# A change to a kernel

A Trainium2 kernel in Tile for eight cores. Each change is traced through the code before it is run; then its result is given, and at the end why.

## The inputs

From the reference program:

~~~python
kernel_name = 'mk_prb_d1_jaxref_r4_7d77a6'
~~~

The reference program's inputs, by name, type and shape, before any split over the cores:

~~~text
L0_attn_queries: bfloat16 [4, 1024, 256]
L0_attn_Wq: bfloat16 [256, 1024]
L0_attn_Wkv: bfloat16 [256, 2048]
L0_attn_Wout: bfloat16 [1024, 256]
L0_attn_bout: bfloat16 [256]
L0_ffn_w_gate: bfloat16 [704, 256]
L0_ffn_w_up: bfloat16 [704, 256]
L0_ffn_w_down: bfloat16 [256, 704]
~~~

## The kernel

This version passes the check below. Parts that the changes do not touch are left out, as marked.

~~~python
import numpy as np
from concourse import bass, mybir
from concourse.libnrt import (
    PhysicalAddress,
    get_dma_mask_from_physical,
    logical_to_physical_core_id,
)
from concourse.masks import make_identity
BF = mybir.dt.bfloat16
F32 = mybir.dt.float32
ALU = mybir.AluOpType
ACT = mybir.ActivationFunctionType
AX = mybir.AxisListType
ENG = mybir.EngineType
NTOK = 1024
HALF = 512
NP = 4
NKT = 8
RN22 = float(2.0**22)
SIXTH = float((1.0 + 2.0**-21) / 6.0)
GUARD_MID = float(127 << 23)
GUARD_DEV = float(96 << 23)
T0 = 16.9
ORDER = (
    117, 118, 110, 1, 6, 132, 112, 97, 4, 10, 17, 46, 125, 43, 2, 33, 12, 61, 45, 25, 26, 27, 28, 47, 135, 126,
    21, 22, 23, 24, 122, 19, 7, 9, 0, 5, 87, 3, 44, 111, 73, 15, 119, 8, 18, 14, 35, 36, 37, 38, 39, 40, 41, 42,
    29, 76, 11, 13, 98, 89, 16, 140, 141, 75, 85, 78, 50, 51, 52, 53, 31, 20, 91, 34, 48, 49, 32, 99, 65, 66, 67,
    68, 62, 60, 116, 104, 113, 54, 55, 56, 57, 64, 30, 100, 101, 102, 103, 138, 139, 114, 115, 120, 121, 133, 134,
    58, 63, 106, 107, 108, 109, 129, 80, 59, 79, 74, 130, 131, 69, 70, 71, 72, 86, 92, 123, 124, 77, 81, 82, 83,
    84, 105, 93, 94, 95, 96, 127, 128, 136, 137, 88, 90
)
DUE = (
    ((0, 1, 4, 5, 6, 7), -43.5),
    ((20, 21, 22, 25, 26, 27), -4.5),
    ((46, 47, 48), 11.5),
    ((55, 56, 57, 60, 61, 62), 1.0),
    ((63, 64, 65, 66, 67, 68, 71), -30.0),
    ((73, 74, 75, 76, 77, 78, 79, 80, 83), -0.5),
    ((98, 99, 100), -4.5),
    ((104, 105, 106, 109, 110, 111), -53.5),
    ((132, 133, 134, 135, 136, 137, 140), 56.5),
    ((143, 144, 145), -20.0),
    ((148, 149, 150), -12.5),
    ((151, 152, 153, 154, 155, 156, 157, 158, 161), 15.0),
    ((180, 181, 182, 183, 184, 185, 188), 3.5),
    ((193, 194, 195), 117.5),
    ((213, 214, 215, 216, 217, 218, 221), 74.0),
    ((224, 225, 226), -40.5),
    ((241, 242, 243, 244, 245, 246, 249), -25.0),
    ((252, 253, 254), -29.0),
    ((312,), 87.0),
)
ON = (
)
def input_shard_spec():
    return {
        "L0_attn_queries": (("core_a", "core_b"), None, None),
        "L0_ffn_w_gate": (("core_a", "core_b", "hbm"), None),
        "L0_ffn_w_up": (("core_a", "core_b", "hbm"), None),
        "L0_ffn_w_down": (("core_a", "core_b", "hbm"), None),
    }
def _rope_tables():
    inv = 1.0 / 10000.0 ** (np.arange(0, 32, 2, dtype=np.float32) / np.float32(32))
    ang = np.arange(NTOK, dtype=np.float32)[:, None] * inv[None, :].astype(np.float32)
    cos, sin = np.cos(ang).astype(np.float32), np.sin(ang).astype(np.float32)
    c = np.ones((64, NTOK), np.float32)
    s = np.zeros((64, NTOK), np.float32)
    c[0:32:2], c[1:32:2] = cos.T, cos.T
    s[0:32:2], s[1:32:2] = -sin.T, sin.T
    tab = np.stack([np.concatenate([c, c]), np.concatenate([s, s])], axis=1)
    return tab
class Op:
    def __init__(self, eng, cost, fn, deps=(), bg=None, lat=0.2, ring=None):
        self.eng, self.cost, self.fn, self.deps, self.bg, self.lat, self.ring = eng, cost, fn, list(deps), bg, lat, ring
        self.costs = eng if isinstance(eng, dict) else {"DVE": cost, "ACT": cost - 0.1} if eng == "any" else {eng: cost}
        self.end = None
        self.after = []
        self.readers = []
class Planner:
    def __init__(self, t0, rings):
        self.t = {e: t0 for e in ("PE", "DVE", "ACT", "Pool", "SP")}
        self.rings = {k: [[] for _ in range(n)] for k, n in rings.items()}
        self.fill, self.smm, self.pend = [], [], []
    def add(self, *a, **k):
        op = Op(*a, **k)
        (self.smm if op.ring == "s" else self.fill if op.eng == "PE" else self.pend).append(op)
        return op
    def ready(self, op, eng):
        t = self.t[eng]
        for d in op.deps:
            if d.end is None:
                return None
            t = max(t, d.end + (d.lat if d.eng_used != eng or eng != "PE" else 0))
        if op.ring:
            for d in self.rings[op.ring][0]:
                if d.end is None:
                    return None
                t = max(t, d.end + 0.1)
        if any(d.end is None for d in op.after):
            return None
        return t
    def emit(self, op, eng, start):
        if op.ring:
            r = self.rings[op.ring]
            r.pop(0)
            r.append(op.readers)
        op.eng_used = eng
        op.end = start + op.costs[eng]
        self.t[eng] = op.end
        op.fn(eng)
    def pick(self, eng):
        best = None
        bgs = None
        for op in self.pend:
# ... lines 115 to 119 left out
            if len(op.costs) > 1:
                t += 0.25 if eng == "ACT" else op.costs[eng] - min(op.costs.values())
            if op.bg is None:
                if best is None or t < best[0]:
                    best = (t, op)
            else:
                key = (max(t, self.t[eng] + 0.05), op.bg)
                if bgs is None or key < bgs[0]:
                    bgs = (key, op, t)
# ... lines 129 to 131 left out
    def pick_pe(self):
        c = None
        for i, op in enumerate(self.fill[: self.window]):
            t = self.ready(op, "PE")
            if t is not None and (c is None or t + self.skip * i < c[2]):
                c = (t, op, t + self.skip * i)
        if self.smm:
            t = self.ready(self.smm[0], "PE")
            if t is not None and (c is None or t <= c[0] + self.s_bias):
                return t, self.smm[0]
        return c and c[:2]
    def run(self):
        while self.fill or self.smm or self.pend:
            c = []
            p = self.pick_pe()
            if p:
                c.append((p[0], 1, "PE", p[1]))
            for i, e in enumerate(("DVE", "ACT", "Pool", "SP")):
                p = self.pick(e)
                if p:
                    c.append((p[0], 2 + i, e, p[1]))
            t, _, eng, op = min(c, key=lambda x: x[:2])
            if self.smm and op is self.smm[0]:
                self.smm.remove(op)
                self.emit(op, eng, t + (0 if self.last_s else 0.2))
                self.last_s = True
            else:
                (self.fill if eng == "PE" else self.pend).remove(op)
                if eng == "PE":
                    self.last_s = False
                self.emit(op, eng, t)
def kernel(tc, ins, outs):
# ... lines 164 to 175 left out
    with ExitStack() as es:
# ... lines 177 to 182 left out
        dram = es.enter_context(tc.tile_pool(name="dram", bufs=1, space=bass.MemoryType.DRAM))
        psS = es.enter_context(tc.psum_pool(name="psS", bufs=3))
        psM = es.enter_context(tc.psum_pool(name="psM", bufs=2))
        xt = const.tile([128, 8, 256], BF, name="xt")
        wq = const.tile([128, 2, 512], BF, name="wq")
        wk = const.tile([128, 2, 512], BF, name="wk")
        wv = const.tile([128, 2, 512], BF, name="wv")
        tab = const.tile([128, 2, NTOK], BF, name="tab")
        wf = const.tile([128, 3, 176], BF, name="wf")
        bo = const.tile([128, 256], BF, name="bo")
        wo = const.tile([128, 2, 4, 256], BF, name="wo")
        def load_x(eng, t, n, sel):
            eng.dma_start(
                out=xt[:, t : t + n, :],
                in_=x_in[0, bass.ds(sel * HALF + (t % 4) * 128, n * 128), :].rearrange("(t p) d -> p t d", p=128),
            )
        wcols = lambda w, o: w[:, bass.ds(hh * 512 + o, 512)].rearrange("(c p) n -> p c n", p=128)
        with tc.manual_schedule(engines={ENG.SP, ENG.Activation}):
            eps = const.tile([128, 1], F32, name="eps")
            nc.vector.memset(eps[:], 1e-5)
            zeros = const.tile([128, 512], BF, name="zeros")
# ... lines 204 to 206 left out
            warm = const.tile([128, 1], F32, name="warm")
# ... lines 208 to 213 left out
            nc.sync.dma_start(out=tab[:, :, 512:1024], in_=table[:, :, bass.ds(hh * HALF, HALF)])
            for i, w in enumerate((wg_in, wu_in, wd_in)):
                nc.sync.dma_start(out=wf[:, i, :], in_=w[:, :].flatten().rearrange("(p f) -> p f", p=128))
            nc.sync.dma_start(out=bo[:], in_=bo_in[None, :].broadcast_to((128, 256)))
            nc.sync.dma_start(out=wo[:, 0], in_=wo_in[bass.ds(hh * 512, 512), :].rearrange("(c p) n -> p c n", p=128))
            nc.sync.dma_start(out=wo[:, 1], in_=wo_in[bass.ds(oth * 512, 512), :].rearrange("(c p) n -> p c n", p=128))
        ident = const.tile([128, 128], BF, name="ident")
        make_identity(nc, ident[:])
        V = const.tile([128, NKT, 8, 65], BF, name="V")
        nc.gpsimd.memset(V[:, :, :, 64:65], 1.0)
        ones = const.tile([128, 1], BF, name="ones")
        nc.gpsimd.memset(ones[:], 1.0)
        fin = [const.tile([128, w], BF, name=f"fin{b}") for b, w in enumerate((512, 256, 260))]
        every = [const.tile([128, 8, w], BF, name=f"every{b}") for b, w in enumerate((512, 256))]
        last = [const.tile([64, 8, 260], BF, name=f"last{i}") for i in range(2)]
        nc.gpsimd.memset(fin[2][:, 256:260], 0.0)
        wqs = const.tile([128, 2, 128], BF, name="wqs")
        wks = const.tile([128, 2, 128], BF, name="wks")
        def swap_cols(eng, dst, src):
            a, b_ = (t.rearrange("p c (n two) -> p c n two", two=2) for t in (src, dst))
            for j in range(2):
                eng.tensor_copy(out=b_[:, :, :, j], in_=a[:, :, :, 1 - j])
        swap_cols(nc.gpsimd, wks[:], wk[:, :, 0:128])
        swap_cols(nc.gpsimd, wqs[:], wq[:, :, 0:128])
        mv = const.tile([128, 8, 2], F32, name="mv")
        rstd = const.tile([128, 8], F32, name="rstd")
        nb = const.tile([128, 8], F32, name="nb")
        xn = const.tile([128, 8, 256], BF, name="xn")
        xnT = const.tile([128, 2, NTOK], BF, name="xnT")
        def ln_stats(ts):
            sts = []
            for t in ts:
                sts.append(small.tile([128, 6], F32, name=f"st{t % 4}"))
                nc.vector.bn_stats(out=sts[-1][:], in_=xt[:, t, :])
            for t, st in zip(ts, sts):
                nc.vector.bn_aggr(out=mv[:, t, :], in_=st[:])
        def ln_rstd(b, neg):
            bs = slice(b * 4, b * 4 + 4)
            sd = small.tile([128, 4], F32, name="sd")
            nc.scalar.activation(out=sd[:], in_=mv[:, bs, 1], func=ACT.Sqrt, bias=eps[:])
            nc.vector.reciprocal(out=rstd[:, bs], in_=sd[:])
            if neg:
                nc.vector.scalar_tensor_tensor(out=nb[:, bs], in0=mv[:, bs, 0], scalar=-1.0, in1=rstd[:, bs], op0=ALU.mult, op1=ALU.mult)
        def ln_xn(t, eng):
            if eng is nc.scalar:
                nc.scalar.activation(out=xn[:, t, :], in_=xt[:, t, :], func=ACT.Identity, scale=rstd[:, t : t + 1], bias=nb[:, t : t + 1])
            else:
                eng.tensor_scalar(
                    out=xn[:, t, :], in0=xt[:, t, :], scalar1=mv[:, t, 0:1], scalar2=rstd[:, t : t + 1],
                    op0=ALU.subtract, op1=ALU.mult,
                )
        def job_xT(tp, act):
            ps = psM.tile([128, 2, 2, 128], BF, name="m", tag="m")
            for i in range(2):
                for c in range(2):
                    nc.tensor.transpose(out=ps[:, c, i, :], in_=xn[:, tp * 2 + i, c * 128 : c * 128 + 128], identity=ident[:])
            (nc.scalar.copy if act else nc.vector.tensor_copy)(
                out=xnT[:, :, tp * 256 : tp * 256 + 256], in_=ps[:].rearrange("p c i q -> p c (i q)")
            )
        pl = Planner(T0, {"m": 2, "s": 3})
        pl.window, pl.s_bias, pl.skip, pl.last_s = 57, -0.05, 0.01, False
        add = pl.add
        E = {"DVE": nc.vector, "ACT": nc.scalar, "Pool": nc.gpsimd, "SP": nc.sync}
        def copy(eng, out, in_):
            (nc.scalar.copy if eng == "ACT" else nc.vector.tensor_copy)(out=out, in_=in_)
        def mtile(shape, dt):
            return psM.tile(shape, dt, name="m", tag="m")
        QT = const.tile([128, NP, NTOK], BF, name="QT")
        KT = const.tile([128, NP, NTOK], BF, name="KT")
        done = {}
        def proj(ps, w, sl):
            for c in range(2):
                nc.tensor.matmul(ps, lhsT=w[:, c, :], rhs=xnT[:, c, sl], start=c == 0, stop=c == 1)
        def qk0(name, w, ws, dst, qb, deps):
            sl = slice(qb * 512, qb * 512 + 512)
            d = {}
            def mm(i, m):
                def f(_):
                    d["ps", i] = mtile([128, 512], F32)
                    proj(d["ps", i][:], m, sl)
                return f
            def t1(_):
                d["t1"] = rope.tile([128, 512], BF, name="t1")
                nc.vector.tensor_tensor(out=d["t1"][:], in0=d["ps", 0][:], in1=tab[:, 0, sl], op=ALU.mult)
            def ev(eng):
                d["t2"] = rope.tile([128, 512], BF, name="t2")
                copy(eng, d["t2"][:], d["ps", 1][:])
            def t2(_):
                nc.vector.tensor_tensor(out=d["t2"][:], in0=d["t2"][:], in1=tab[:, 1, sl], op=ALU.mult)
            def ad(_):
                nc.vector.tensor_tensor(out=dst[:, 0, sl], in0=d["t1"][:], in1=d["t2"][:], op=ALU.add)
            a = add("PE", 0.5, mm(0, w[:, :, 0:128]), deps, ring="m")
            b_ = add("PE", 0.5, mm(1, ws), deps, ring="m")
            o1 = add("DVE", 0.6, t1, [a])
            o2 = add("ACT", 0.48, ev, [b_])
            a.readers, b_.readers = [o1], [o2]
            o3 = add("DVE", 0.34, t2, [o2])
            done[name, 0, qb] = add("DVE", 0.34, ad, [o1, o3])
        def qk(name, w, dst, p, qb, due):
            sl = slice(qb * 512, qb * 512 + 512)
            d = {}
            def mm(_):
                d["ps"] = mtile([128, 512], F32)
                proj(d["ps"][:], w[:, :, p * 128 : p * 128 + 128], sl)
            def ev(eng):
                d["raw"] = rope.tile([128, 512], BF, name="raw")
                copy(eng, d["raw"][:], d["ps"][:])
            def sw(_):
                d["sw"] = rope.tile([128, 512], BF, name="sw")
                r2, s2 = (t[:].rearrange("(n two) f -> n two f", two=2) for t in (d["raw"], d["sw"]))
                for j in range(2):
                    nc.sync.dma_start(out=s2[:, j, :], in_=r2[:, 1 - j, :])
            def t1(eng):
                E[eng].tensor_tensor(out=dst[:, p, sl], in0=d["raw"][:], in1=tab[:, 0, sl], op=ALU.mult)
            def t2(eng):
                E[eng].tensor_tensor(out=d["sw"][:], in0=d["sw"][:], in1=tab[:, 1, sl], op=ALU.mult)
            def ad(eng):
                E[eng].tensor_tensor(out=dst[:, p, sl], in0=dst[:, p, sl], in1=d["sw"][:], op=ALU.add)
            a = add("PE", 0.5, mm, [xTop[2 * qb], xTop[2 * qb + 1]], ring="m")
            e = add("any", 0.58, ev, [a] + ringdep("rope"))
            a.readers = [e]
            dm = add("SP", 0.8, sw, [e], lat=2.3)
            o1 = add({"DVE": 0.34, "Pool": 1.11}, 0, t1, [e], bg=due)
            o2 = add({"DVE": 0.34, "Pool": 1.11}, 0, t2, [dm], bg=due)
            o3 = add({"DVE": 0.34, "Pool": 1.11}, 0, ad, [o1, o2], bg=due)
            used("rope", [o3])
            done[name, p, qb] = o3
        rings = {"rope": [[]] * 4}
        def ringdep(k):
            return list(rings[k][0])
        def used(k, ops):
            rings[k] = rings[k][1:] + [ops]
        def v(kt):
            d = {}
            def mm(_):
                d["ps"] = mtile([128, 512], F32)
                for c in range(2):
                    nc.tensor.matmul(d["ps"][:], lhsT=xnT[:, c, kt * 128 : kt * 128 + 128], rhs=wv[:, c, :], start=c == 0, stop=c == 1)
            def ev(eng):
                copy(eng, V[:, kt, :, 0:64], d["ps"][:].rearrange("p (h d) -> p h d", d=64))
            a = add("PE", 0.5, mm, [xTop[kt // 2]], ring="m")
            a.readers = [add("any", 0.58, ev, [a])]
            done["V", kt] = a.readers[0]
        def xT(tp):
            d = {}
            def mm(_):
                d["ps"] = mtile([128, 2, 2, 128], BF)
                for i in range(2):
                    for c in range(2):
                        nc.tensor.transpose(out=d["ps"][:, c, i, :], in_=xn[:, tp * 2 + i, c * 128 : c * 128 + 128], identity=ident[:])
            def ev(eng):
                copy(eng, xnT[:, :, tp * 256 : tp * 256 + 256], d["ps"][:].rearrange("p c i q -> p c (i q)"))
            a = add("PE", 0.3, mm, [xnop[tp * 2], xnop[tp * 2 + 1]], ring="m")
            xTop[tp] = add("any", 0.4, ev, [a])
            a.readers = [xTop[tp]]
        def quant(src, dst, n, deps, due):
            nb_ = n // 16
            P = 128
            d = {}
            blk = lambda a: a.rearrange("p (b k) -> p b k", k=16)
            rsb = lambda t: t[:].unsqueeze(2).broadcast_to((P, nb_, 16))
            def f1(_):
                d["am"] = small.tile([P, nb_], F32, name="q_am")
                nc.vector.tensor_reduce(out=d["am"][:], in_=blk(src()), axis=AX.X, op=ALU.max, apply_absolute_value=True)
            def f2(_):
                d["sc"] = small.tile([P, nb_], F32, name="q_sc")
                nc.vector.tensor_scalar(out=d["sc"][:], in0=d["am"][:], scalar1=SIXTH, scalar2=1e-12, op0=ALU.mult, op1=ALU.max)
            def f3(_):
                d["rs"] = small.tile([P, nb_], F32, name="q_rs")
                nc.vector.reciprocal(out=d["rs"][:], in_=d["sc"][:])
            def f4(eng):
                d["v"] = ffn.tile([P, n], F32, name="q_v")
                E[eng].tensor_tensor(out=blk(d["v"][:]), in0=blk(src()), in1=rsb(d["rs"]), op=ALU.mult)
            def f5(eng):
                d["c"] = ffn.tile([P, n], F32, name="q_c")
                if eng == "ACT":
                    nc.scalar.activation(out=d["c"][:], in_=d["v"][:], func=ACT.Abs)
                    return
                nc.vector.tensor_scalar(
                    out=d["c"][:].bitcast(mybir.dt.int32), in0=d["v"][:].bitcast(mybir.dt.int32), scalar1=0x7FFFFFFF,
                    scalar2=None, op0=ALU.bitwise_and,
                )
            def f6(_):
                nc.vector.tensor_scalar(out=d["c"][:], in0=d["c"][:], scalar1=1.0, scalar2=RN22, op0=ALU.max, op1=ALU.mult)
            def f7(_):
                nc.gpsimd.tensor_tensor(out=d["v"][:], in0=d["v"][:], in1=d["c"][:], op=ALU.add)
            def f8(_):
                nc.gpsimd.tensor_tensor(out=d["v"][:], in0=d["v"][:], in1=d["c"][:], op=ALU.subtract)
            def f9(eng):
                E[eng].tensor_tensor(out=blk(dst()), in0=blk(d["v"][:]), in1=rsb(d["sc"]), op=ALU.mult)
            m = n / 1000.0
            o = add("DVE", 0.05 + 1.08 * m, f1, deps, bg=due)
            o = add("DVE", 0.09, f2, [o], bg=due)
            o = add("DVE", 0.05 + 0.43 * m, f3, [o], bg=due)
            dp = {"DVE": 0.05 + 1.08 * m, "Pool": 2.4 * m}
            o = add(dp, 0, f4, [o] + ringdep("q"), bg=due)
            o = add("DVE", 0.05 + 0.57 * m, f5, [o], bg=due)
            o = add("DVE", 0.05 + 0.57 * m, f6, [o], bg=due)
            o = add("Pool", 2.4 * m, f7, [o])
            o = add("Pool", 2.4 * m, f8, [o])
            o = add(dp, 0, f9, [o], bg=due)
            used("q", [o])
            return o
        rings["q"] = [[]] * 2
        wqd = const.tile([128, 528], BF, name="wqd")
        wdr = dram.tile([3, 22528], BF, name="wdr")
        wrow = const.tile([88, 2, 256], BF, name="wrow")
        wdrow = const.tile([32, 768], BF, name="wdrow")
        nc.gpsimd.memset(wdrow[:, 704:768], 0.0)
        wmine = const.tile([128, 544], BF, name="wmine")
        wall = const.tile([128, 8, 544], BF, name="wall")
        def ffn_weights(deps, due):
            o = quant(lambda: wf[:].rearrange("p a b -> p (a b)"), lambda: wqd[:], 528, deps, due)
            d = {}
            def bounce(_):
                nc.sync.dma_start(out=wdr[:, :].rearrange("a (p f) -> p a f", p=128), in_=wqd[:].rearrange("p (a f) -> p a f", a=3))
                nc.sync.dma_start(out=wrow[:], in_=wdr[0:2, :].rearrange("a (p f) -> p a f", p=88))
                nc.sync.dma_start(out=wdrow[:, 0:704], in_=wdr[2, :].rearrange("(p f) -> p f", p=32))
            def mm(_):
                ps = d["ps"] = mtile([128, 1024], BF)
                for i in range(2):
                    for c in range(2):
                        o_ = (i * 2 + c) * 88
                        nc.tensor.transpose(out=ps[:, o_ : o_ + 88], in_=wrow[:, i, c * 128 : c * 128 + 128], identity=ident[0:88, 0:88])
                for c in range(6):
                    o_ = 352 + c * 32
                    nc.tensor.transpose(out=ps[:, o_ : o_ + 32], in_=wdrow[:, c * 128 : c * 128 + 128], identity=ident[0:32, 0:32])
            def ev(eng):
                copy(eng, wmine[:], d["ps"][:, 0:544])
            def send(_):
                with tc.collective(replica_groups=groups, shared_outs=[wall[:]], sems=1) as cc:
                    (recv,) = cc.sems
                    inc = cc.remote_dma_broadcast_einops(wall[:], wmine[:], remote_sem=recv, repeat="R p f -> S p R f")
                    cc.wait_inc(recv, inc, acquire=[wall[:]])
            o = add("SP", 0.3, bounce, [o], lat=5.5)
            done["wrow"] = o
            def finish():
                a = add("PE", 0.5, mm, [done["wrow"]], ring="m")
                e = add("any", 0.5, ev, [a])
                a.readers = [e]
                done["wall"] = add("Pool", 0.3, send, [e], lat=5.0)
            return finish
        blocks = [(p, o, n) for o, n in ((0, 512), (512, 256), (768, 128), (896, 128)) for p in range(NP)]
        OTX = const.tile([128, NP * 512 + 32], BF, name="OTX")
        ORX = const.tile([128, NP * 512 + 32], BF, name="ORX")
        split = lambda t: t[:, 0 : NP * 512].rearrange("p (a q) -> p a q", a=NP)
        RC = [const.tile([128, 32], F32, name=f"RC{q}") for q in range(2)]
        nc.gpsimd.memset(RC[1][:], 1.0)
        OT = [split(OTX), const.tile([128, NP, 512], BF, name="OT1")]
        OR = split(ORX)
        PT, On, pvop, exps = {}, {}, {}, {"all": []}
        pt_tile, pt_blocks = {}, {}
        for i, (p, _, n) in enumerate(blocks):
            j, u0 = ((i, 0), (4 + p // 2, p % 2 * 4), (6, p * 2), (7, p * 2))[i // 4]
            PT[i] = (j, u0)
            pt_blocks.setdefault(j, []).append(i)
        def pt(i):
            j, u0 = PT[i]
            return pt_tile[j][:, u0:8]
        def scores(i):
# ... lines 474 to 476 left out
            for u in range(NKT // per):
                d = {}
                def mm(_, u=u, d=d):
                    s = d["s"] = psS.tile([128, 2, 512], F32, name="s")
                    for j in range(per):
                        kt = u * per + j
                        for h in range(2):
                            r = slice(h * 64, h * 64 + 64)
                            nc.tensor.matmul(
                                s[:, h, j * nq : j * nq + nq], lhsT=KT[r, p, kt * 128 : kt * 128 + 128], rhs=QT[r, p, q0 : q0 + nq],
                                start=True, stop=True, tile_position=(h * 64, 0),
                            )
                def ex(_, u=u, d=d):
                    if PT[i][0] not in pt_tile:
                        pt_tile[PT[i][0]] = ptp.tile([128, NKT, 2, 512], BF, name="PT")
                    nc.scalar.activation(out=pt(i)[:, u], in_=d["s"][:], func=ACT.Exp, scale=0.125)
# ... lines 493 to 500 left out
        def pv_mm(ps, i, h, qt, kt, start, stop):
            p, q0, nq = blocks[i]
            per = 512 // nq
            o = (kt % per) * nq + qt * 128
            nc.tensor.matmul(ps, lhsT=pt(i)[:, kt // per, h, o : o + 128], rhs=V[:, kt, 2 * p + h, :], start=start, stop=stop)
        def pv(i):
# ... lines 507 to 514 left out
            for heads in banks:
# ... lines 516 to 518 left out
                def mm(_, g=0, d=d, groups_=groups_, heads=heads, nh=nh):
                    if g == 0:
                        d["ps"] = mtile([128, nh, n, 65], F32)
                    h, qt = groups_[g]
                    for kt in range(NKT):
                        pv_mm(d["ps"][:, h - heads[0], qt, :], i, h, qt, kt, kt == 0, kt == NKT - 1)
                def nrm(_, d=d, heads=heads, nh=nh):
                    ps = d["ps"]
                    if blk not in On:
                        On[blk] = small.tile([128, 4, 128], BF, name="On")
                    rec = RC[qb][:].rearrange("p (a h t) -> p a h t", a=NP, h=2)[:, p, heads[0] : heads[0] + nh, o : o + n]
                    nc.vector.reciprocal(out=rec, in_=ps[:, :, :, 64])
                    nc.vector.tensor_tensor(
                        out=On[blk][:, 0:n, heads[0] * 64 : heads[0] * 64 + nh * 64].rearrange("p t (h d) -> p h t d", h=nh),
                        in0=ps[:, :, :, 0:64], in1=rec.unsqueeze(3).broadcast_to((128, nh, n, 64)), op=ALU.mult,
                    )
                first = None
                for g in range(ng):
                    f = lambda e_, g=g, mm=mm: mm(e_, g)
                    deps = ([exps[i, u] for u in range(8 * nq // 512)] + [done["V", kt] for kt in range(NKT)]) if g == 0 else [last]
                    last = add("PE", 0.3, f, deps, ring="m" if g == 0 else None)
                    first = first or last
                    pvop[i].append(last)
                nop = add("DVE", 0.37 + 0.045 * ng, nrm, [last])
                first.readers = [nop]
                nops.append(nop)
            d2 = {}
            def tr(_):
                d2["ps"] = mtile([128, 512], BF)
                for qt in range(n):
                    nc.tensor.transpose(out=d2["ps"][:, qt * 128 : qt * 128 + 128], in_=On[blk][:, qt, :], identity=ident[:])
            def ev(eng):
                copy(eng, OT[qb][:, p, q0 % 512 : q0 % 512 + nq], d2["ps"][:, 0:nq])
            def finish():
                a = add("PE", 0.07 * n, tr, nops, ring="m")
                e = add("any", 0.1 + 0.07 * n, ev, [a])
                a.readers = [e]
                done["OT", i] = e
            return finish
        def exchange():
            def cp(_):
                nc.vector.tensor_copy(out=OTX[:, NP * 512 :], in_=RC[0][:])
            def send(_):
                with tc.collective(replica_groups=groups, shared_outs=[ORX[:]], sems=2) as cc:
                    recv, passed = cc.sems
                    met = cc.remote_sem_update_broadcast(passed).ins
                    for arm in tc.SwitchCoreId([ENG.Pool], n=512):
                        rank = arm.logical % 8
                        lp = arm.logical - rank + (rank ^ 1)
                        pd = logical_to_physical_core_id(lp, arm.node_id_4, trn_type="TRN2")
                        mask = get_dma_mask_from_physical(arm.pa.phys, pd)
                        pa = PhysicalAddress.from_phys(pd)
                        cc.remote_dma_fused([
                            bass.RemoteDMATransfer(
                                dma_engine_mask=mask, srcs=[OTX[:]],
                                dsts=[bass.Dst(ORX[:], rid=pa.rid, pnc=pa.pnc, write_sem=recv.sem)],
                                alu_op=bass.HOSTGEN_ALU_COPY,
                            )
                        ])
                    cc.wait_inc(recv, 16, acquire=[ORX[:]])
                    cc.wait_inc(passed, met.remote_sem_inc(), acquire=[ORX[:]])
            o = add("DVE", 0.1, cp, [done["OT", 3]])
            done["OR"] = add("Pool", 0.3, send, [o], lat=5.0)
        xq = const.tile([128, 4, 256], BF, name="xq")
        xqT = const.tile([128, 2, 512], BF, name="xqT")
        acc = const.tile([128, 4, 256], F32, name="acc")
        hq = [const.tile([128, 768], BF, name=f"hq{t}") for t in range(2)]
        for t in range(2):
            nc.gpsimd.memset(hq[t][:, 704:768], 0.0)
        hT = const.tile([128, 2, 6, 128], BF, name="hT")
        def xquant(tp, due):
            d = {}
            def f(i):
                def g(eng):
                    if i == 0:
                        d["x"] = ffn.tile([128, 2, 256], F32, name="xnf")
                    t = 4 + tp * 2 + i
                    if eng == "ACT":
                        nc.scalar.activation(out=d["x"][:, i, :], in_=xt[:, t, :], func=ACT.Identity, scale=rstd[:, t : t + 1], bias=nb[:, t : t + 1])
                        return
                    nc.vector.tensor_scalar(
                        out=d["x"][:, i, :], in0=xt[:, t, :], scalar1=mv[:, t, 0:1], scalar2=rstd[:, t : t + 1],
                        op0=ALU.subtract, op1=ALU.mult,
                    )
                return g
            def ac(i):
                def g(_):
                    t = tp * 2 + i
                    nc.gpsimd.tensor_tensor(out=acc[:, t, :], in0=xt[:, 4 + t, :], in1=bo[:], op=ALU.add)
                return g
            a0 = add("DVE", 0.33, f(0), [done["K", 0, 1]], bg=due)
            a1 = add("DVE", 0.33, f(1), [a0], bg=due)
            o = quant(lambda: d["x"][:].rearrange("p t d -> p (t d)"),
                      lambda: xq[:, tp * 2 : tp * 2 + 2, :].rearrange("p t d -> p (t d)"), 512, [a1], due)
            for i in range(2):
                done["acc0", tp * 2 + i] = add("Pool", 0.63, ac(i), [o])
            d2 = {}
            def mm(_):
                d2["ps"] = mtile([128, 2, 2, 128], BF)
                for i in range(2):
                    for c in range(2):
                        nc.tensor.transpose(out=d2["ps"][:, c, i, :], in_=xq[:, tp * 2 + i, c * 128 : c * 128 + 128], identity=ident[:])
            def ev(eng):
                copy(eng, xqT[:, :, tp * 256 : tp * 256 + 256], d2["ps"][:].rearrange("p c i q -> p c (i q)"))
            def finish():
                a = add("PE", 0.3, mm, [o], ring="m")
                a.readers = [add("any", 0.4, ev, [a])]
                done["xqT", tp] = a.readers[0]
            return finish
        hf = {}
        def gu(t, j):
            d = {}
            def mm(name, off):
                def f(_):
                    ps = d[name] = mtile([128, 352], F32)
                    for c in range(2):
                        nc.tensor.matmul(
                            ps[:], lhsT=xqT[:, c, t * 128 : t * 128 + 128],
                            rhs=wall[:, j * 4 : j * 4 + 4, off + c * 88 : off + c * 88 + 88], start=c == 0, stop=c == 1,
                        )
                return f
            def th(_):
                d["th"] = ffn.tile([128, 352], F32, name="th")
                nc.scalar.activation(out=d["th"][:], in_=d["g"][:], func=ACT.Tanh, scale=0.5)
            def ha(_):
                d["ha"] = ffn.tile([128, 352], F32, name="ha")
                nc.vector.scalar_tensor_tensor(out=d["ha"][:], in0=d["th"][:], scalar=1.0, in1=d["g"][:], op0=ALU.add, op1=ALU.mult)
            def hm(_):
                if t not in hf:
                    hf[t] = ffn.tile([128, 704], F32, name="hf")
                nc.vector.scalar_tensor_tensor(
                    out=hf[t][:, j * 352 : j * 352 + 352], in0=d["ha"][:], scalar=0.5, in1=d["u"][:], op0=ALU.mult, op1=ALU.mult
                )
# ... lines 652 to 658 left out
        rings["hf"] = [[]] * 2
        def hquant(t, due):
            done["hq", t] = quant(lambda: hf[t][:], lambda: hq[t % 2][:, 0:704], 704,
                                  [done["hf", t, 0], done["hf", t, 1]] + ([done["hT", t - 2]] if t >= 2 else []), due)
            used("hf", [done["hq", t]])
        def htr(t):
            d = {}
            def mm(_):
                d["ps"] = mtile([128, 6, 128], BF)
                for c in range(6):
                    nc.tensor.transpose(out=d["ps"][:, c, :], in_=hq[t % 2][:, c * 128 : c * 128 + 128], identity=ident[:])
            def ev(eng):
                copy(eng, hT[:, t % 2], d["ps"][:])
            a = add("PE", 0.45, mm, [done["hq", t]] + ([done["down", t - 2]] if t >= 2 else []), ring="m")
            a.readers = [add("any", 0.55, ev, [a])]
            done["hT", t] = a.readers[0]
        def down(t):
            d = {}
            def mm(_):
                ps = d["ps"] = mtile([128, 256], F32)
                for c in range(6):
                    nc.tensor.matmul(ps[:], lhsT=hT[:, t % 2, c, :], rhs=wall[:, :, 352 + c * 32 : 384 + c * 32], start=c == 0, stop=c == 5)
            def ad(_):
                nc.vector.tensor_tensor(out=acc[:, t, :], in0=d["ps"][:], in1=acc[:, t, :], op=ALU.add)
            a = add("PE", 0.8, mm, [done["hT", t]], ring="m")
            a.readers = [add("DVE", 0.34, ad, [a, done["acc0", t]])]
            done["down", t] = a.readers[0]
        osrc = [(1, OR, p) for p in range(NP)] + [(0, OT[1], p) for p in range(NP)]
        def out_mm(ps, t, ks):
            for k in ks:
                o, src, p = osrc[k]
                nc.tensor.matmul(ps, lhsT=src[:, p, t * 128 : t * 128 + 128], rhs=wo[:, o, p, :], start=k == 0, stop=k == 7)
        def outp(t):
            d = {}
            def mm(_):
                d["ps"] = mtile([128, 256], F32)
                out_mm(d["ps"][:], t, range(8))
            def ad(_):
                nc.vector.tensor_tensor(out=fin[max(t - 1, 0)][:, t % 2 * 256 * (t < 2) : t % 2 * 256 * (t < 2) + 256], in0=d["ps"][:], in1=acc[:, t, :], op=ALU.add)
            a = add("PE", 1.1, mm, [done["OR"], done["down", t]] + [done["OT", i] for i in (range(4, 8) if t < 2 else range(8, 12))], ring="m")
            a.readers = [add("DVE", 0.34, ad, [a])]
            done["fin", t] = a.readers[0]
        def gather(b):
            with tc.collective(replica_groups=groups, shared_outs=[every[b][:]], sems=1) as cc:
                (recv,) = cc.sems
                inc = cc.remote_dma_broadcast_einops(every[b][:], fin[b][:], remote_sem=recv, repeat="R p f -> S p R f")
                cc.wait_inc(recv, inc, acquire=[every[b][:]])
        def gather_last():
            with tc.collective(replica_groups=groups, shared_outs=[t[:] for t in last], sems=2) as cc:
                inc = [
                    cc.remote_dma_broadcast_einops(t[:], fin[2][i * 64 : i * 64 + 64, :], remote_sem=cc.sems[i], repeat="R p f -> S p R f")
                    for i, t in enumerate(last)
                ]
                for i, t in enumerate(last):
                    cc.wait_inc(cc.sems[i], inc[i], acquire=[t[:]])
        o_view = out[:, :, :].rearrange("b (h t p) d -> p t (b h) d", h=2, p=128)
        def store0():
            for r in range(8):
                nc.sync.dma_start(out=o_view[:, 0:2, r], in_=every[0][:, r, :].rearrange("p (t d) -> p t d", d=256))
        def store1():
            nc.sync.dma_start(out=o_view[:, 2, 0], in_=fin[1][:])
            nc.sync.dma_start(out=o_view[:, 2, 1:8], in_=every[1][:, 1:8, :])
        def store2():
            nc.sync.dma_start(out=o_view[:, 3, 0], in_=fin[2][:, 0:256])
            for i, eng in enumerate((nc.sync, nc.scalar)):
                eng.dma_start(out=o_view[i * 64 : i * 64 + 64, 3, 1:8], in_=last[i][:, 1:8, 0:256])
        def last_tile():
            d = {}
            def pvm(kts):
                def f(_):
                    if kts[0] == 0:
                        d["pv"] = mtile([128, 2, 65], F32)
                    for kt in kts:
                        for h in range(2):
                            nc.tensor.matmul(
                                d["pv"][:, h, :], lhsT=pt(15)[:, kt // 4, h, kt % 4 * 128 : kt % 4 * 128 + 128], rhs=V[:, kt, 6 + h, :],
                                start=kt == 0 and h == 0, stop=kt == NKT - 1, skip_group_check=True,
                            )
                return f
            def nrm(_):
                d["on"] = small.tile([128, 4, 128], BF, name="On")
                nc.vector.reciprocal(out=last_rec, in_=d["pv"][:, :, 64])
                nc.vector.tensor_tensor(
                    out=d["on"][:, 0, :].rearrange("p (h d) -> p h d", h=2), in0=d["pv"][:, :, 0:64],
                    in1=last_rec.unsqueeze(2).broadcast_to((128, 2, 64)), op=ALU.mult,
                )
            def tr(_):
                d["tr"] = mtile([128, 128], BF)
                nc.tensor.transpose(out=d["tr"][:], in_=d["on"][:, 0, :], identity=ident[:])
            def ev(_):
                nc.vector.tensor_copy(out=OT[1][:, NP - 1, 384:512], in_=d["tr"][:])
            def om(ks):
                def f(_):
                    if ks[0] == 0:
                        d["po"] = psS.tile([128, 2, 512], F32, name="s")
                    out_mm(d["po"][:, 0, 0:256], 3, ks)
                return f
            def ad(_):
                nc.vector.tensor_tensor(out=fin[2][:, 0:256], in0=d["po"][:, 0, 0:256], in1=acc[:, 3, :], op=ALU.add)
            c = add("PE", 0.9, om(range(6)), [done["OR"], done["OT", 12], done["OT", 13], pl.smm[-1]], ring="s")
            pl.smm.remove(c)
            pl.fill.append(c)
            c6 = add("PE", 0.15, om([6]), [c, done["OT", 14]])
            a = add("PE", 0.3, pvm(range(4)), [exps[15, 0]] + [done["V", kt] for kt in range(NKT)], ring="m")
            b = add("PE", 0.3, pvm(range(4, 8)), [a, exps[15, 1]])
# ... lines 764 to 767 left out
            t.readers = [e]
            g = add("DVE", 0.4, lambda _: guard_most(), [done["OR"], done["OT", 14]], bg=99)
            n.after = [g]
            add("DVE", 0.1, lambda _: guard_last(), [e])
            c7 = add("PE", 0.15, om([7]), [c6, e])
            c.readers = [add("DVE", 0.34, ad, [c7, done["down", 3]])]
            pl.goal = c.readers[0]
        dev = const.tile([128, 2, 32], F32, name="dev")
        last_rec = RC[1][:].rearrange("p (a h t) -> p a h t", a=NP, h=2)[:, NP - 1, :, 3]
        def guard_most():
            nc.vector.tensor_scalar(
                out=dev[:, 0, :], in0=ORX[:, NP * 512 :].bitcast(mybir.dt.int16), scalar1=GUARD_MID / 65536, scalar2=65536.0,
                op0=ALU.subtract, op1=ALU.mult,
            )
            nc.vector.tensor_scalar(
                out=dev[:, 1, :], in0=RC[1][:].bitcast(mybir.dt.int32), scalar1=GUARD_MID, scalar2=None, op0=ALU.subtract,
            )
            nc.vector.tensor_reduce(out=fin[2][:, 258:259], in_=dev[:].rearrange("p a b -> p (a b)"), axis=AX.X, op=ALU.max, apply_absolute_value=True)
        def guard_last():
            nc.vector.tensor_scalar(
                out=fin[2][:, 256:258], in0=last_rec.bitcast(mybir.dt.int32), scalar1=GUARD_MID, scalar2=None, op0=ALU.subtract,
            )
        def dummy():
            ps = psS.tile([128, 2, 512], F32, name="s")
            nc.tensor.matmul(ps[:, 0, :], lhsT=zeros[:, 0:128], rhs=zeros[:], start=True, stop=True)
        with tc.manual_schedule(engines={ENG.PE, ENG.DVE, ENG.Activation, ENG.SP}):
# ... lines 794 to 799 left out
            for i in range(12):
                dummy()
            job_xT(0, False)
            job_xT(1, False)
            xTop, xnop = {}, {}
            for tp in range(2):
                xTop[tp] = Op("DVE", 0, None)
                xTop[tp].end, xTop[tp].eng_used = T0, "DVE"
            st = [add("DVE", 0.83, lambda _, a=a: ln_stats((a, a + 1)), bg=-1) for a in (4, 6)]
            def sq(_):
                nonlocal_sd["sd"] = small.tile([128, 4], F32, name="sd")
                nc.scalar.activation(out=nonlocal_sd["sd"][:], in_=mv[:, 4:8, 1], func=ACT.Sqrt, bias=eps[:])
                nc.scalar.activation(out=warm[:], in_=eps[:], func=ACT.Exp)
# ... lines 813 to 815 left out
            def rc(_):
                nc.vector.reciprocal(out=rstd[:, 4:8], in_=nonlocal_sd["sd"][:])
                nc.vector.scalar_tensor_tensor(out=nb[:, 4:8], in0=mv[:, 4:8, 0], scalar=-1.0, in1=rstd[:, 4:8], op0=ALU.mult, op1=ALU.mult)
            o = add("DVE", 0.3, rc, [o])
            for t in range(4, 8):
                xnop[t] = add("any", 0.38, lambda e_, t=t: ln_xn(t, E[e_]), [o], bg=-1)
            qk0("K", wk[:], wks[:], KT, 0, [xTop[0], xTop[1]])
            qk0("Q", wq[:], wqs[:], QT, 0, [xTop[0], xTop[1]])
# ... lines 824 to 894 left out
            outp(1)
            g0 = add("Pool", 0.3, lambda _: gather(0), [done["fin", 0], done["fin", 1]], lat=6)
            add("SP", 0.3, lambda _: store0(), [g0])
            down(3)
# ... lines 899 to 910 left out
            outp(2)
            g1 = add("Pool", 0.3, lambda _: gather(1), [done["fin", 2]], lat=4)
            add("SP", 0.3, lambda _: store1(), [g1])
            scores(13)
# ... lines 915 to 922 left out
            last_tile()
            pl.fill = [pl.fill[i] for i in ORDER]
            for steps, due in DUE:
                for i in steps:
                    pl.pend[i].bg = due
            for i, eng in ON:
                pl.pend[i].costs = {eng: pl.pend[i].costs[eng]}
            pl.run()
            gather_last()
            store2()
        bad = const.tile([64, 2], F32, name="bad")
        for i, t in enumerate(last):
            nc.vector.tensor_reduce(out=bad[:, i : i + 1], in_=t[:, :, 256:260], axis=AX.XY, op=ALU.max, apply_absolute_value=True)
        bad16 = const.tile([64, 2], BF, name="bad16")
        nc.vector.tensor_scalar(out=bad16[:], in0=bad[:], scalar1=GUARD_DEV, scalar2=None, op0=ALU.is_gt)
        psb = psM.tile([1, 1], F32, name="m", tag="m")
        for i in range(2):
            nc.tensor.matmul(psb[:], lhsT=bad16[:, i : i + 1], rhs=ones[0:64, :], start=i == 0, stop=i == 1)
        cnt = const.tile([1, 1], mybir.dt.int32, name="cnt")
        nc.vector.tensor_copy(out=cnt[:], in_=psb[:])
        unsafe = nc.values_load(cnt[0:1, 0:1], min_val=0, max_val=1024)
        def slow_pair(p):
# ... lines 945 to 950 left out
            for i, dst, halves in ((0, QT, (1,)), (1, KT, (0, 1))):
                ws = (wqs, wks)[i]
                swap_cols(nc.vector, ws[:], w3[i])
                for hf_ in halves:
                    sl = slice(hf_ * 512, hf_ * 512 + 512)
                    tt = []
                    for k, w in enumerate((w3[i], ws)):
                        ps = psM.tile([128, 512], F32, name="m", tag="m")
                        proj(ps[:], w, sl)
                        tt.append(rope.tile([128, 512], BF, name=f"t{k + 1}"))
                        nc.vector.tensor_tensor(out=tt[k][:], in0=ps[:], in1=tab[:, k, sl], op=ALU.mult)
                    nc.vector.tensor_tensor(out=dst[:, 0, sl], in0=tt[0][:], in1=tt[1][:], op=ALU.add)
            for g in range(2):
                ps = psM.tile([128, 4, 128], F32, name="m", tag="m")
# ... lines 965 to 971 left out
            for t in range(4):
                on = small.tile([128, 4, 128], BF, name="On")[:, 0, :]
                for h in range(2):
                    r = slice(h * 64, h * 64 + 64)
                    s = psS.tile([128, 2, 512], F32, name="s")
# ... lines 977 to 981 left out
                    mx = small.tile([128, 1], F32, name="mx")
                    nc.vector.tensor_reduce(out=mx[:], in_=s[:].rearrange("p a b -> p (a b)"), axis=AX.X, op=ALU.max)
                    nc.vector.tensor_scalar(out=mx[:], in0=mx[:], scalar1=-0.125, scalar2=None, op0=ALU.mult)
                    pt = ptp.tile([128, NKT, 2, 512], BF, name="PT")
                    pr = pt[:, 0, :, :].rearrange("p a b -> p (a b)")
                    nc.scalar.activation(out=pr, in_=s[:].rearrange("p a b -> p (a b)"), func=ACT.Exp, scale=0.125, bias=mx[:])
                    ps = psM.tile([128, 1024], BF, name="m", tag="m")
# ... lines 989 to 992 left out
                    pv = psM.tile([128, 65], F32, name="m", tag="m")
                    for kt in range(NKT):
                        nc.tensor.matmul(pv[:], lhsT=pq[:, kt * 128 : kt * 128 + 128], rhs=V[:, kt, h, :], start=kt == 0, stop=kt == NKT - 1)
                    rc = small.tile([128, 1], F32, name="rc")
                    nc.vector.reciprocal(out=rc[:], in_=pv[:, 64:65])
                    nc.vector.tensor_scalar(out=on[:, r], in0=pv[:, 0:64], scalar1=rc[:], scalar2=None, op0=ALU.mult)
                ps = psM.tile([128, 128], BF, name="m", tag="m")
                nc.tensor.transpose(out=ps[:], in_=on, identity=ident[:])
                ot = OT[1][:, 0, t * 128 : t * 128 + 128]
                nc.vector.tensor_copy(out=ot, in_=ps[:])
                pf = psM.tile([128, 256], F32, name="m", tag="m")
                nc.tensor.matmul(pf[:], lhsT=ot, rhs=wo3, start=True, stop=True)
                nc.vector.tensor_tensor(out=acc[:, t, :], in0=pf[:], in1=acc[:, t, :], op=ALU.add)
        with tc.If(unsafe > 0):
            with tc.For_i(0, 2 * NP, 1) as p:
                slow_pair(p)
            for b, (t, n) in enumerate(((0, 2), (2, 1), (3, 1))):
# ... lines 1010 to 1017 left out
~~~

## The check

Each version is built for the chip and then run in the instruction-level simulator with its race detector on. The run must end, and the outputs must be finite and agree with the reference within bounds. A version can fail by a data race, a semaphore race, a deadlock, NaN or inf, wrong values, a read of memory that it has not written, or a refusal by the build. The simulator fills memory that was never written with NaN and refuses most reads of bytes that still belong to an earlier tile. Tile gives a tile its slot at its first write; tiles of one tag take their slots in the order in which the code first writes them, while other ready work may be reordered; a deadlock over slots is found when the kernel is built.

## Change 1, to the kernel above

~~~diff
--- before.py
+++ after.py
@@ -22,35 +22,44 @@
 GUARD_DEV = float(96 << 23)
 T0 = 16.9
 ORDER = (
-    117, 118, 110, 1, 6, 132, 112, 97, 4, 10, 17, 46, 125, 43, 2, 33, 12, 61, 45, 25, 26, 27, 28, 47, 135, 126,
-    21, 22, 23, 24, 122, 19, 7, 9, 0, 5, 87, 3, 44, 111, 73, 15, 119, 8, 18, 14, 35, 36, 37, 38, 39, 40, 41, 42,
-    29, 76, 11, 13, 98, 89, 16, 140, 141, 75, 85, 78, 50, 51, 52, 53, 31, 20, 91, 34, 48, 49, 32, 99, 65, 66, 67,
-    68, 62, 60, 116, 104, 113, 54, 55, 56, 57, 64, 30, 100, 101, 102, 103, 138, 139, 114, 115, 120, 121, 133, 134,
-    58, 63, 106, 107, 108, 109, 129, 80, 59, 79, 74, 130, 131, 69, 70, 71, 72, 86, 92, 123, 124, 77, 81, 82, 83,
-    84, 105, 93, 94, 95, 96, 127, 128, 136, 137, 88, 90
+    62, 61, 106, 107, 108, 109, 1, 111, 9, 119, 91, 117, 118, 25, 26, 27, 28, 129, 4, 125, 6, 5, 113, 110, 97, 21,
+    22, 23, 24, 10, 73, 2, 17, 8, 76, 78, 19, 75, 12, 7, 3, 0, 46, 11, 65, 66, 67, 68, 99, 43, 104, 33, 135, 15,
+    63, 14, 16, 112, 132, 45, 85, 29, 87, 32, 13, 18, 116, 122, 89, 133, 134, 31, 44, 20, 50, 51, 52, 53, 64, 48,
+    49, 35, 36, 37, 38, 47, 60, 79, 123, 124, 140, 141, 39, 40, 41, 42, 80, 34, 100, 101, 102, 103, 98, 54, 55,
+    56, 57, 58, 59, 74, 130, 131, 77, 105, 69, 70, 71, 72, 92, 120, 121, 81, 82, 83, 84, 127, 128, 30, 114, 115,
+    126, 93, 94, 95, 96, 86, 90, 88, 136, 137, 138, 139
 )
 DUE = (
-    ((0, 1, 4, 5, 6, 7), -43.5),
-    ((20, 21, 22, 25, 26, 27), -4.5),
-    ((46, 47, 48), 11.5),
-    ((55, 56, 57, 60, 61, 62), 1.0),
-    ((63, 64, 65, 66, 67, 68, 71), -30.0),
-    ((73, 74, 75, 76, 77, 78, 79, 80, 83), -0.5),
-    ((98, 99, 100), -4.5),
-    ((104, 105, 106, 109, 110, 111), -53.5),
-    ((132, 133, 134, 135, 136, 137, 140), 56.5),
-    ((143, 144, 145), -20.0),
-    ((148, 149, 150), -12.5),
-    ((151, 152, 153, 154, 155, 156, 157, 158, 161), 15.0),
-    ((180, 181, 182, 183, 184, 185, 188), 3.5),
-    ((193, 194, 195), 117.5),
-    ((213, 214, 215, 216, 217, 218, 221), 74.0),
-    ((224, 225, 226), -40.5),
-    ((241, 242, 243, 244, 245, 246, 249), -25.0),
-    ((252, 253, 254), -29.0),
-    ((312,), 87.0),
+    ((0, 1, 4, 5, 6, 7), -29.0),
+    ((20, 21, 22, 25, 26, 27), 23.0),
+    ((46, 47, 48), -9.5),
+    ((55, 56, 57, 60, 61, 62), 19.0),
+    ((63, 64, 65, 66, 67, 68, 71), -92.5),
+    ((73, 74, 75, 76, 77, 78, 79, 80, 83), 10.0),
+    ((98, 99, 100), -14.0),
+    ((104, 105, 106, 109, 110, 111), -67.5),
+    ((132, 133, 134, 135, 136, 137, 140), 36.5),
+    ((143, 144, 145), -31.5),
+    ((148, 149, 150), -57.0),
+    ((151, 152, 153, 154, 155, 156, 157, 158, 161), 29.5),
+    ((180, 181, 182, 183, 184, 185, 188), 47.0),
+    ((193, 194, 195), 107.0),
+    ((213, 214, 215, 216, 217, 218, 221), 82.5),
+    ((224, 225, 226), 30.5),
+    ((241, 242, 243, 244, 245, 246, 249), 39.0),
+    ((252, 253, 254), -39.5),
+    ((312,), 115.5),
 )
 ON = (
+    (7, "ACT"), (17, "DVE"), (18, "ACT"), (20, "Pool"), (22, "Pool"), (23, "ACT"), (25, "DVE"), (26, "Pool"), (40,
+    "DVE"), (41, "DVE"), (42, "DVE"), (44, "DVE"), (46, "Pool"), (51, "ACT"), (52, "ACT"), (53, "DVE"), (61,
+    "DVE"), (62, "Pool"), (66, "DVE"), (67, "DVE"), (78, "Pool"), (79, "DVE"), (98, "Pool"), (99, "DVE"), (100,
+    "DVE"), (101, "ACT"), (102, "DVE"), (104, "DVE"), (109, "DVE"), (111, "Pool"), (114, "ACT"), (135, "DVE"),
+    (136, "DVE"), (141, "DVE"), (143, "DVE"), (144, "Pool"), (145, "DVE"), (148, "Pool"), (149, "DVE"), (150,
+    "DVE"), (156, "DVE"), (157, "DVE"), (161, "DVE"), (183, "Pool"), (184, "DVE"), (190, "DVE"), (194, "DVE"),
+    (195, "Pool"), (221, "Pool"), (224, "DVE"), (226, "DVE"), (233, "ACT"), (245, "DVE"), (249, "Pool"), (250,
+    "DVE"), (252, "DVE"), (253, "DVE"), (260, "DVE"), (268, "ACT"), (273, "ACT"), (282, "DVE"), (290, "ACT"),
+    (301, "DVE"), (305, "ACT"), (309, "ACT")
 )
 def input_shard_spec():
     return {
@@ -271,7 +280,7 @@
                 out=xnT[:, :, tp * 256 : tp * 256 + 256], in_=ps[:].rearrange("p c i q -> p c (i q)")
             )
         pl = Planner(T0, {"m": 2, "s": 3})
-        pl.window, pl.s_bias, pl.skip, pl.last_s = 57, -0.05, 0.01, False
+        pl.window, pl.s_bias, pl.skip, pl.last_s = 53, -0.05, 0.01, False
         add = pl.add
         E = {"DVE": nc.vector, "ACT": nc.scalar, "Pool": nc.gpsimd, "SP": nc.sync}
         def copy(eng, out, in_):
@@ -407,7 +416,7 @@
             o = add("DVE", 0.05 + 0.43 * m, f3, [o], bg=due)
             dp = {"DVE": 0.05 + 1.08 * m, "Pool": 2.4 * m}
             o = add(dp, 0, f4, [o] + ringdep("q"), bg=due)
-            o = add("DVE", 0.05 + 0.57 * m, f5, [o], bg=due)
+            o = add({"DVE": 0.05 + 0.57 * m, "ACT": 0.2 + 0.72 * m}, 0, f5, [o], bg=due)
             o = add("DVE", 0.05 + 0.57 * m, f6, [o], bg=due)
             o = add("Pool", 2.4 * m, f7, [o])
             o = add("Pool", 2.4 * m, f8, [o])
~~~

### Trace

1. The diff, hunk by hunk.
- `ORDER`: the issue preference of the PE ops in `pl.fill`. It decides the order in which tag "m" (psM, 2 slots) is first written.
- `DUE`: the same nineteen index groups, with new `bg` values for background ops.
- `ON`: was empty, now 65 pairs. Each runs `pl.pend[i].costs = {eng: pl.pend[i].costs[eng]}`.
- `pl.window`: 57 becomes 53.
- `f5` in `quant`: DVE only becomes DVE or ACT; it touches `q_v` and `q_c`.

2. Is `ORDER` still a permutation? `pl.fill = [pl.fill[i] for i in ORDER]` would drop an op or issue one twice. The rows hold 26, 28, 26, 25, 25 and 12 entries, 142 in all. By decade: 0 to 9 appear in rows 1 and 2; 10 to 19 in rows 1 to 3; 20 to 29 in rows 1 to 3; 30 to 39 in rows 2 to 5 (30 in row 5, 34 in row 4); 40 to 49 in rows 2 to 4; 50 to 59 in rows 3 to 5; 60 to 69 throughout; 70 to 79, with 74 and 77 in row 5; 80 to 89, with 86 and 88 in row 6; 90 to 99; 100 to 109, with 105 in row 5; 110 to 119; 120 to 129, with 126 in row 6; 130 to 141. Each value is there once. It is a permutation.

3. Can a reordered PE op run before its operands exist? `ready` returns None while any `d.end is None`, and `run` only takes ops that `pick_pe` returned. So position is a preference and dependencies still gate. Example: 138 to 141 at the tail of the numbering should be `a`, `b`, `t`, `c7` of `last_tile`. 140 and 141 sit at positions 90 and 91, ahead of 136 to 139 at positions 138 to 141. They remain unready until their producers are emitted, by `add("PE", 0.15, om([7]), [c6, e])` for `c7`.

4. Does the smaller window strand something? `self.fill[: self.window]` shows 53 ops. If all 53 were blocked by ops beyond them and nothing else was ready, `min(c, ...)` would raise on an empty list. For the tail case, position 90 to position 141 is a distance of 51, so op 140 at the head of the remaining list still has op 139 at index 51, inside 53. Chains such as 25, 26, 27, 28 or 93 to 96 stay adjacent and rising, so an opened PV group finds its next step near by. The full dependency list is partly left out (lines 824 to 894, 915 to 922), so the middle cannot be simulated completely. Nothing printed shows a stall.

5. PSUM slots: can a new tag order make a wait on a later instruction? For "m", `emit` pops the oldest reader list and appends the new op's. `ready` demands that every reader in `rings[op.ring][0]` has an end. So the third "m" tile is first written only after all readers of the first have been emitted; its slot wait points at earlier instructions only. This holds for every permutation. For `c`, ring "s" does the same after `pl.smm.remove(c)`. Closed by the ring test.

6. Accumulation bits under the new interleaving. In `pv`'s `mm` each (h, qt) group runs its eight kt steps inside one op, so two groups in one bank are never open together. In `last_tile` the two heads share a bank, with `start=kt == 0 and h == 0`: op `a` starts and `b` depends on `a`. The Trainium skill's PSUM page says a first matmul without the clear overwrites where bits are clear, so head 1 overwrites and then accumulates. Other ops between them use another slot, thus another bank.

7. `ON` indices: does each named engine exist in `costs`? A missing key would stop the build. The `DUE` groups fix the numbering.
- (20,21,22),(25,26,27) are the `t1,t2,ad` of `qk`, so 18 and 23 are the "any" evacuations: "ACT" is legal. 20, 22, 26 "Pool" are legal in `{"DVE": 0.34, "Pool": 1.11}`.
- (63 to 68, 71) is `ffn_weights`' quant: 66 is `f4`, 67 is `f5`.
- (73 to 80, 83) is `xquant`: 73, 74 are `f(0)`, `f(1)`; 78 is `f4` ("Pool" legal), 79 is `f5` ("DVE" legal).
- (132 to 137, 140): 135 `f4`, 136 `f5`.
- (151 to 158, 161): 156 `f4`, 157 `f5`, 161 `f9`.
- (180 to 185, 188): 183 `f4` Pool, 184 `f5`.
- (213 to 218, 221): 221 `f9` Pool.
- (241 to 246, 249): 245 `f5` DVE, 249 `f9` Pool.
- 98, 111, 144, 148, 195 "Pool" are qk steps.
- 7 "ACT" is `ln_xn(7)`, an "any" op.
- 101, 114, 233, 268, 273, 290, 305, 309 "ACT" and 51, 52 fall in omitted parts. Each would have to be an op with "ACT" in its `costs`, such as an "any" evacuation. 309 lies just before `guard_most` at 312, which leaves 310 and 311 for `n` and `e`, so it belongs to an earlier op. Not closable from the print alone.

8. Are the Pool placements legal in memory? `t1`, `t2`, `ad` use `d["raw"]`, `d["sw"]`, `dst`, `tab`: all SBUF. `f4` and `f9` use `xnf`, `hf`, `q_v`, `q_rs`, `q_sc`: all SBUF. No Pool op meets PSUM.

9. `f5` on ACT. The branch `nc.scalar.activation(out=d["c"][:], in_=d["v"][:], func=ACT.Abs)` already exists and returns. It writes fp32 SBUF `q_c`, the same bytes `f6` reads. Of the seven quants, 67, 79, 136, 157, 184 and 245 are pinned to DVE, which leaves 217 (hquant of token tile 2) free to go to ACT. Is the value the same? The skill's ScalarE page puts abs in every table set with a budget of 1 ULP; `f6` then takes max with 1.0 and scales by 2^22, so the rounding constant is practically unchanged. The constructor takes a dict for `eng` with cost 0, as `f4` does.

10. SBUF slots under the new due values. `f4` waits on `ringdep("q")`, the `f9` of two quants earlier, fixed at `add` time, so `q_v` and `q_c` have at most two live users even though hquant 3 (39.0) is now preferred before hquant 2 (82.5). hquant 2 waits on xquant 1, and hquant 3 on hquant 1. For `hf` the ring is `rings["hf"]`; for the rope tiles of `qk` `ringdep("rope")`. `q_am`, `q_sc`, `q_rs`, `On`, `th`, `ha` have no printed ring; their pools' `bufs` are left out, so a slot cycle there can be neither shown nor excluded. It is the residual risk, since a preferred `f2` could be emitted before an old `f9`.

11. Ordering hazards across engines: every moved access is to a Tile tile, and Tile tracks RAW, WAR and WAW by tile history, so the shift of an op from DVE to Pool brings its own semaphore. The collectives' bodies are unchanged, and `gather(0)`, `gather(1)`, `send` still depend on the same ops.

12. Weighing. No certain fault was found: the list is a permutation, every decodable engine key exists, and operands are legal. The riskiest new access is `f5`'s ACT write to `q_c`, closed by `[o] + ringdep("q")` on the preceding `f4`. What remains possible is a slot deadlock in unringed tags, then a planner stall. The forecast is a pass.

Verdict before the run: it passes the check (chance of passing: 85 in 100).

### Result

The version read memory that it had not written, or went out of bounds.

~~~text
concourse.bass_interp.WorkerFailure: Worker process crashed during simulation: 3 (exit code 1), 5 (exit code 1), 8 (exit code 1)
Worker 3 raised RuntimeError: Attempt to read data for sbuf tensor OTX_195 (id: 41) accessed memory that's partially uninitialized
(The other workers' errors are in this exception's `raised`, and on stderr.)
~~~

## Trying a fix

Worker 3 reports a read of `OTX_195` while part of it is unwritten; the other workers' errors are cut from the message. `send` reads all of `OTX[:]`. Its columns come from the four `ev` copies into `OT[0]` for blocks 0 to 3, and from `cp`. Yet `cp` waits only for `done["OT", 3]`, and `send` only for `cp`. The new `ORDER`, with the new `DUE` and `ON`, likely lets block 3 be copied while an earlier block is still pending, so the send is issued first and Tile sees no write to wait for. The repair must supply all four copies as dependencies, which keeps the new order. The guard has the same slip: `guard_most` reads all of `RC[1]` but waits only for `done["OT", 14]`; the `memset` to 1.0 would hide a missed `nrm`.

~~~diff
--- before.py
+++ after.py
@@ -552,4 +552,5 @@
                 first.readers = [nop]
                 nops.append(nop)
+                done.setdefault(("RC", qb), []).append(nop)
             d2 = {}
             def tr(_):
@@ -587,5 +588,5 @@
                     cc.wait_inc(recv, 16, acquire=[ORX[:]])
                     cc.wait_inc(passed, met.remote_sem_inc(), acquire=[ORX[:]])
-            o = add("DVE", 0.1, cp, [done["OT", 3]])
+            o = add("DVE", 0.1, cp, [done["OT", i] for i in range(4)])
             done["OR"] = add("Pool", 0.3, send, [o], lat=5.0)
         xq = const.tile([128, 4, 256], BF, name="xq")
@@ -776,5 +777,5 @@
             e = add("DVE", 0.17, ev, [t])
             t.readers = [e]
-            g = add("DVE", 0.4, lambda _: guard_most(), [done["OR"], done["OT", 14]], bg=99)
+            g = add("DVE", 0.4, lambda _: guard_most(), [done["OR"], done["OT", 14]] + done["RC", 1], bg=99)
             n.after = [g]
             add("DVE", 0.1, lambda _: guard_last(), [e])
~~~

The planner can no longer issue `cp` or `send` before all 2048 block columns of `OTX` have their copies, and `cp` fills the last 32. The guard now follows every `nrm` recorded for `RC[1]`. No tile is added. The new risks are a missing `done["OT", i]` if a left-out `finish` call comes after `exchange`, a planner stall because `n` waits for the guard while holding an "m" slot, and a second hidden ordering fault. These look less likely than a pass. Chance of passing: 82 in 100.

The patched version passed the check.

The run confirms that `OTX` is fully written before it is read; it was on the simulator, not on a chip. The second hunk, on `cp`, cures the fault and gives up only the freedom to send before blocks 0 to 2 are copied. The cause says `guard_most` "waits only for `done["OT", 14]`"; it also waits for `done["OR"]`. The first and third hunks, which order the guard after `nrm`, were not tested apart from the second, so their need is not proven. The pass also shows that the left-out `finish` calls of blocks 0 to 3 come before `exchange`, which the forecast left open.

## Why change 1 failed

The deciding rule comes from the code. `ready` looks only at `op.deps`, the ring and `op.after`, so a writer that none of these names, directly or through other ops, may be emitted after its reader. Tile orders accesses as the code issues them, and a late `ev` is then only a write after the read. The old schedule happened to emit the evacuations of blocks 0 to 2 before the send; no edge protected them.

A chip would be harmed: the peer would receive stale bytes in `ORX`, which `out_mm` multiplies by `wo`. The guard reads only the reciprocal columns, so it need not notice. Not run.

The trace in hindsight. Step 11 went wrong: "`gather(0)`, `gather(1)`, `send` still depend on the same ops." The sentence itself is true; the false part is the assumption that those dependencies covered the bytes sent. `srcs=[OTX[:]]` set beside `[done["OT", 3]]` shows that one of the four block copies is named. Tile's history cannot repair a send issued too early.

Step 3's "dependencies still gate" holds only for dependencies that are listed; it examined operands of PE ops and took `last_tile` as its example. Step 12's "no certain fault" inherits the gap, with the risk placed on slot deadlocks and a planner stall instead. That the new order really flips needs the left-out `add` calls, but the missing edges are printed, and the patched version passed with them added.

Three smaller slips: step 10 says hquant 3 is "now preferred" before hquant 2, yet the old values, -25.0 against 74.0, already preferred it. Step 2 puts 10 to 19 in "rows 1 to 3", but row 1 has none. It also puts 60 to 69 "throughout", but row 6 has none.

To carry over. When a change permutes a list-scheduled kernel, compare each consumer's `deps` with every writer of the bytes it reads, above all for a send of a whole tile filled by several ops; an edge to the last-numbered writer alone is not enough unless the other writers are reached through it.
